# Two-stage block: scan mixing, eight-expert gated FFN, attention with routed experts

A Trainium2 kernel in raw Bass, and a series of changes to it. Each change is traced through the code, then its result is given.

The kernel handles eight sequences in four groups of two, each 512 rows held as four tiles of 128, with the first three groups in an engine `Fori` loop and the last one written out. SP loads `x` and the weights and stores the result from `ln`; Pool splits the streamed weights into high and low float32r parts; the PE multiplies in three passes, ACT evaluates the nonlinear functions and DVE normalises, routes and accumulates. Each group overlaps with the start of the next, whose normalised input, scan and first expert are begun while the current group finishes. `ln` is reused in each group for the normalised input, the normalised FFN output, the attention values and the final result. Order between engines comes from explicit semaphores, whose targets in the groups mostly take the form `g * per + n`; `stored` and `result_ready` start at 32 and 2 through increments made by SP.

## The inputs

The reference program's inputs, by name, type and shape:

~~~text
L0_attn_x: float32 [8, 256, 256]
L0_attn_W: float32 [256, 256]
L0_attn_lam_logit: float32 [4]
L0_attn_eta: float32 [4]
L0_attn_gamma: float32 [256]
L0_attn_beta: float32 [256]
L0_ffn_Wg: float32 [8, 256, 256]
L0_ffn_Wu: float32 [8, 256, 256]
L0_ffn_Wd: float32 [8, 256, 256]
L0_ffn_Ga: float32 [2, 256, 64]
L0_ffn_Gb: float32 [2, 64, 256]
L0_ffn_Ua: float32 [2, 256, 64]
L0_ffn_Ub: float32 [2, 64, 256]
L0_ffn_Da: float32 [2, 256, 64]
L0_ffn_Db: float32 [2, 64, 256]
L0_ffn_Wr: float32 [256, 8]
L0_ffn_temperature: float32 [1]
L1_attn_Wr: float32 [256, 256]
L1_attn_Wk: float32 [256, 256]
L1_attn_Wv: float32 [256, 256]
L1_attn_Wo: float32 [256, 256]
L1_attn_decay: float32 [256]
L1_attn_gn_weight: float32 [256]
L1_attn_gn_bias: float32 [256]
L1_ffn_gate_w: float32 [8, 256]
L1_ffn_expert_w: float32 [8, 256, 256]
L1_ffn_expert_b: float32 [8, 256]
~~~

## The kernel

This version passes the check below. Parts that the changes do not touch are left out, as marked.

~~~python
import math
from contextlib import ExitStack
import numpy as np
import concourse.bass as bass
from concourse import mybir
from concourse.alu_op_type import AluOpType as ALU
F32 = mybir.dt.float32
F32R = mybir.dt.float32r
I32 = mybir.dt.int32
U32 = mybir.dt.uint32
ACT = mybir.ActivationFunctionType
AX = mybir.AxisListType
P = 128
BATCH, TIME, D = 8, 256, 256
E = 8
RANK = 64
LORA = 6
KC = D // P
GB = 2
GT = GB * TIME
TILES = GT // P
GROUPS = BATCH // GB
FIRST_GROUP = 0
SCANS = 4
PAIRS = E // 2
STAGES = 2
ZW = D + E
LN_EPS = 1e-5
GN_EPS = 1e-5
CENTER = 1.0 / math.e
LOWER = 0.5 - math.log(4.0 / 3.0)
LOWER_LOGIT = math.log(LOWER / (1.0 - LOWER))
NAMES = ["mix", "gate0", "up0", "gate1", "up1", "down0", "down1"]
# ... lines 34 to 36 left out
WHERE = {name: n for n, name in enumerate(NAMES)}
FIRST = 2 * 7
PIECES = 2 * len(NAMES)
FRONT_CHAIN = 58
BACK_CHAIN = 63
class Chain:
    def __init__(self, eng, sem, per_group):
        self.eng, self.sem, self.per, self.group, self.count = eng, sem, per_group, 0, 0
    def begin(self, group):
        self.group, self.count = group, 0
    def __call__(self, instruction):
        self.count += 1
        instruction.then_inc(self.sem, 1)
        self.eng.wait_ge(self.sem, self.group * self.per + self.count)
    def end(self):
        assert self.count == self.per, (self.count, self.per)
def build(nc, x, weights, lora_gu, lora_down, router, bias, gamma_row, beta_row, lam_row,
          temp_row, channel_cols, out):
    ctx = ExitStack()
    with ctx:
        def sb(name, shape, dt=F32):
            return ctx.enter_context(nc.sbuf_tensor(name, shape, dt))
        def sem(name):
            return ctx.enter_context(nc.semaphore(name))
# ... lines 61 to 134 left out
        G0, U0, G1, U1, D0, D1, M0, M1 = [
            ctx.enter_context(nc.psum_tensor(n, [P, 512], F32))
            for n in ("G0", "U0", "G1", "U1", "D0", "D1", "M0", "M1")]
        GU = [G0, U0, G1, U1]
        DN = [D0, D1]
        MT = [M0, M1]
        Z = [M0, M1, G1, U1]
        LORA_PS = [G0, U0, G1, U1, D0, D1]
# ... lines 143 to 150 left out
        x_loaded = sem("x_loaded")
        stored = sem("stored")
        const_made = sem("const_made")
        lam_tanh = sem("lam_tanh")
# ... lines 155 to 160 left out
        piece_hi = sem("piece_hi")
        piece_ready = sem("piece_ready")
        chain_setup = sem("chain_setup")
        chain_front = sem("chain_front")
# ... lines 165 to 196 left out
        r_ready = sem("r_ready")
        att_out = sem("att_out")
        moments_ready = sem("moments_ready")
        moments_ps = sem("moments_ps")
        gain_ready = sem("gain_ready")
        normed = sem("normed")
        att_hi_ready = sem("att_hi_ready")
        att_lo_ready = sem("att_lo_ready")
        y_ps = sem("y_ps")
        y_added = sem("y_added")
        proj_ps = sem("proj_ps")
        result_ready = sem("result_ready")
        def at(g, per, n):
            return g * per + n
        def w_at(tile, name, k, cols=slice(0, D)):
            if name == "mix":
                return (mixw_hi if tile is w_hi else mixw_lo)[:, k, cols]
            return tile[:, WHERE[name] - 1, k, cols]
        block = ctx.enter_context(nc.Block())
        @block.sync
        def _(sp):
            def load_x(g):
                rows = x[bass.ds(g * GT, GT), :]
                sp.dma_start(xres[:, :, :], rows.rearrange("(t p) d -> p t d", p=P)).then_inc(x_loaded, 16)
            def load_first(n):
                if n >= TILES:
                    sp.wait_ge(first_lo, n - TILES + 1)
                sp.dma_start(acc[:, n % TILES, :], weights[n, :, :]).then_inc(first_loaded[n % TILES], 16)
            def load_stage(n, slot, used):
                if used is not None:
                    sp.wait_ge(piece_ready, used)
                sp.dma_start(stage[:, slot, :], weights[bass.ds(n, 1), :, :].rearrange("a p d -> p (a d)"))\
                    .then_inc(stage_loaded[slot], 16)
            sp.sem_inc(stored, 32)
            sp.sem_inc(result_ready, 2)
            load_x(0)
            for n in range(TILES):
                load_first(n)
            for s in range(STAGES):
                load_stage(FIRST + s, s, None)
            for n in range(TILES, 8):
                load_first(n)
            sp.wait_ge(xT_ps, 2)
            sp.dma_start(ln[0:RANK, :, :], lora_down[:, :, :]).then_inc(lora_down_loaded, 16)
            for n in range(8, FIRST):
                load_first(n)
            with sp.Fori(1, (PIECES - FIRST) // STAGES) as i:
                for s in range(STAGES):
                    load_stage(i * STAGES + FIRST + s, s, i * STAGES - STAGES + s + 1)
            sp.wait_ge(piece_ready, PIECES - FIRST - 1)
            sp.dma_start(bias_w, bias[:, :]).then_inc(bias_loaded, 16)
            def group(g, nxt):
                if nxt is not None:
                    sp.wait_ge(down_added, at(g, 2 * E, 2))
                    load_x(nxt)
                for j in range(2):
                    sp.wait_ge(result_ready, at(g, 2, j + 1) + 2)
                    rows = out[bass.ds(g * GT + j * 2 * P, 2 * P), :]
                    sp.dma_start(rows.rearrange("(t p) d -> p t d", p=P), ln[:, 2 * j:2 * j + 2, :])\
                        .then_inc(stored, 16)
            with sp.Fori(0, GROUPS - 1) as g:
                group(g, g + 1)
            group(GROUPS - 1, None)
            sp.wait_ge(stored, 32 * GROUPS + 32)
        @block.gpsimd
        def _(pool):
            nc.gpsimd.memset(ident[:, :], 0.0).then_inc(const_made, 1)
            nc.gpsimd.iota(expert_id[:, :], pattern=[[1, E]], base=0, channel_multiplier=0,
                           allow_small_or_imprecise_dtypes=True).then_inc(const_made, 1)
            nc.gpsimd.memset(carry_gain[:, 0, :], 0.0).then_inc(const_made, 1)
            pool.wait_ge(const_made, 3)
            nc.gpsimd.affine_select(out=ident[:, :], in_=ident[:, :], compare_op=ALU.not_equal, fill=1.0,
                                    base=0, pattern=[[-1, P]], channel_multiplier=1).then_inc(const_made, 1)
            nc.gpsimd.affine_select(out=carry_gain[:, 0, :], in_=carry_gain[:, 0, :],
                                    compare_op=ALU.not_equal, fill=1.0, base=0, pattern=[[-1, TIME]],
                                    channel_multiplier=1).then_inc(const_made, 1)
            def add_beta(g):
                pool.wait_ge(xn_ready, at(g, 1, 1))
                for t in range(TILES):
                    last = nc.gpsimd.tensor_tensor(xres[:, t, :], xres[:, t, :], beta[:, :], ALU.add)
                last.then_inc(beta_added, 1)
            pool.wait_ge(const_loaded, 16 * 5)
            add_beta(0)
            half_hi = w_hi[:, :, :, :].rearrange("p m k d -> p (m k d)")
            half_lo = w_lo[:, :, :, :].rearrange("p m k d -> p (m k d)")
            with pool.Fori(0, (PIECES - FIRST) // STAGES) as i:
                for s in range(STAGES):
                    col = i * (STAGES * D) + (FIRST - KC + s) * D
                    pool.wait_ge(stage_loaded[s], i * 16 + 16)
                    nc.gpsimd.tensor_copy(half_hi[:, bass.ds(col, D)], stage[:, s, :]).then_inc(piece_hi, 1)
                    pool.wait_ge(piece_hi, i * STAGES + s + 1)
                    nc.gpsimd.tensor_tensor(half_lo[:, bass.ds(col, D)], stage[:, s, :],
                                            half_hi[:, bass.ds(col, D)].bitcast(F32), ALU.subtract)\
                        .then_inc(piece_ready, 1)
            pool.wait_ge(piece_ready, PIECES - FIRST)
            nc.gpsimd.memset(mean_w, 1.0 / P).then_inc(mean_w_made, 1)
            def att_low(g):
                for c in range(KC):
                    pool.wait_ge(att_hi_ready, at(g, KC, c + 1))
                    nc.gpsimd.tensor_tensor(att_lo[:, c, :], ln[:, 2 * c:2 * c + 2, :].rearrange("p b t -> p (b t)"),
                                            att_hi[:, c, :].bitcast(F32), ALU.subtract).then_inc(att_lo_ready, 1)
            with pool.Fori(0, GROUPS - 1) as g:
                add_beta(g + 1)
                att_low(g)
            att_low(GROUPS - 1)
        @block.tensor
        def _(pe):
            def need(name):
                n = 2 * WHERE[name] + 2
                if n <= FIRST:
                    pe.wait_ge(first_lo, n)
                else:
                    pe.wait_ge(piece_ready, n - FIRST)
            def passes(out_ap, pairs, first=True, last=True):
                n = 0
                for a_hi, a_lo, b_hi, b_lo in pairs:
                    for a, b in ((a_hi, b_hi), (a_hi, b_lo), (a_lo, b_hi)):
                        ins = nc.tensor.matmul(out_ap, a, b, start=(first and n == 0),
                                               stop=(last and n == 3 * len(pairs) - 1))
                        n += 1
                return ins
            def lora(i, src, row):
                a, b = src[row:row + RANK, 2 * (i % 2), :], src[row:row + RANK, 2 * (i % 2) + 1, :]
                for k in range(KC):
                    ins = nc.tensor.matmul(LORA_PS[i][:, k * D:(k + 1) * D], a[:, k * P:(k + 1) * P], b,
                                           start=True, stop=True)
                ins.then_inc(lora_ps, 1)
            def transpose_x(g):
                pe.wait_ge(xn_ready, at(g, 1, 1))
                for k in range(KC):
                    for t in range(TILES):
                        ins = nc.tensor.transpose(MT[k][:, t * P:(t + 1) * P], ln[:, t, k * P:(k + 1) * P],
                                                  ident[:, :])
                    ins.then_inc(xT_ps, 1)
            def scan_input(g):
                pe.wait_ge(xT_lo_ready, at(g, KC, KC))
                for t in range(TILES):
                    cols = slice(t * P, (t + 1) * P)
                    passes(Z[t][:, 0:ZW], [(xT_hi[:, k, cols], xT_lo[:, k, cols], mixw_hi[:, k, :], mixw_lo[:, k, :])
                                           for k in range(KC)]).then_inc(z_ps, 1)
            def scan(g):
                pe.wait_ge(z_lo_ready, at(g, TILES, TILES))
                now = (toep_hi[:, 0:P], toep_lo[:, 0:P])
                before = (toep_hi[:, P:TIME], toep_lo[:, P:TIME])
                passes(D0[:, :], [(*now, mid_hi[:, 1, 0, :], mid_lo[:, 1, 0, :])]).then_inc(h_ps, 1)
                passes(D1[:, :], [(*before, mid_hi[:, 1, 0, :], mid_lo[:, 1, 0, :]),
                                  (*now, mid_hi[:, 1, 1, :], mid_lo[:, 1, 1, :])]).then_inc(h_ps, 1)
            def gate_up(g, e):
                for q in range(4):
                    c, up = q // 2, q % 2
                    if e:
                        pe.wait_ge(mid_ready if up else silu_ready, at(g, 2 * E, 2 * (e - 1) + c + 1))
                    name = f"{'up' if up else 'gate'}{e}"
                    if c == 0:
                        need(name)
                    passes(GU[q][:, :], [(w_at(w_hi, name, k, slice(c * P, (c + 1) * P)),
                                          w_at(w_lo, name, k, slice(c * P, (c + 1) * P)),
                                          xT_hi[:, k, :], xT_lo[:, k, :]) for k in range(KC)])\
                        .then_inc(gu_ps, 1)
            def down(g, e):
                need(f"down{e}")
                pe.wait_ge(mid_lo_ready, at(g, 2 * E, 2 * e + 2))
                for t in range(TILES):
                    if t % 2 == 0 and e:
                        pe.wait_ge(down_added, at(g, 2 * E, 2 * (e - 1) + t // 2 + 1))
                    cols = slice(t * P, (t + 1) * P)
                    ins = passes(DN[t // 2][:, (t % 2) * D:(t % 2 + 1) * D],
                                 [(mid_hi[:, e % 2, k, cols], mid_lo[:, e % 2, k, cols],
                                   w_at(w_hi, f"down{e}", k), w_at(w_lo, f"down{e}", k)) for k in range(KC)])
                    if t % 2:
                        ins.then_inc(down_ps, 1)
            def transpose_y(g):
                pe.wait_ge(yn_ready, at(g, 1, 1))
                for k in range(KC):
                    for t in range(TILES):
                        ins = nc.tensor.transpose(MT[k][:, t * P:(t + 1) * P], ln[:, t, k * P:(k + 1) * P],
                                                  ident[:, :])
                    ins.then_inc(yT_ps, 1)
            def logits(g):
                pe.wait_ge(yT_lo_ready, at(g, KC, KC))
                for t in range(TILES):
                    cols = slice(t * P, (t + 1) * P)
                    ins = passes(M1[:, t * E:(t + 1) * E],
                                 [(yT_hi[:, k, cols], yT_lo[:, k, cols], gatew_hi[:, k, :], gatew_lo[:, k, :])
                                  for k in range(KC)])
                ins.then_inc(logit1_ps, 1)
# ... lines 383 to 393 left out
            def expert_pair(g, job):
# ... lines 395 to 400 left out
                else:
                    pe.wait_ge(y_added, at(g, 16, job - 3))
                cols = slice(t * P, (t + 1) * P)
                first = WHERE[f"expert{2 * pair}"] - 1
# ... lines 405 to 408 left out
            def moments(g, step):
                pe.wait_ge(mean_w_made, 1)
                pe.wait_ge(moments_ready, at(g, 2, step + 1))
                src = mv_g[:, :, 0] if step == 0 else spread_g[:, :]
                nc.tensor.matmul(M1[:, 4 * step:4 * step + GB], mean_w, src, start=True, stop=True)\
                    .then_inc(moments_ps, 1)
            def transpose_gates(g):
                pe.wait_ge(gates_ready, at(g, 1, 1))
                for t in range(TILES):
                    ins = nc.tensor.transpose(M0[0:E, t * P:(t + 1) * P], gates[:, t, :], ident[:, :])
                ins.then_inc(gatesT_ps, 1)
            def project_o(g):
                need("o")
                pe.wait_ge(bias_loaded, 16)
                pe.wait_ge(gatesT_ready, at(g, 1, 1))
                pe.wait_ge(att_lo_ready, at(g, KC, KC))
                for t in range(TILES):
                    cols = slice(t * P, (t + 1) * P)
                    o = DN[t // 2][:, (t % 2) * D:(t % 2 + 1) * D]
                    nc.tensor.matmul(o, gatesT[:, cols], bias_w, start=True, stop=False)
                    ins = passes(o, [(att_hi[:, k, cols], att_lo[:, k, cols], w_at(w_hi, "o", k),
                                      w_at(w_lo, "o", k)) for k in range(KC)], first=False)
                    if t % 2:
                        ins.then_inc(proj_ps, 1)
            pe.wait_ge(lora_gu_loaded, 16)
            for i in range(4):
                lora(i, mid[:, :, :].rearrange("p k (h d) -> p (k h) d", h=2), RANK * (i // 2))
            pe.wait_ge(const_made, 5)
            transpose_x(0)
            pe.wait_ge(lora_down_loaded, 16)
            for i in range(4, LORA):
                lora(i, ln, 0)
            need("mix")
            pe.wait_ge(setup_done, 1)
            pe.wait_ge(lora_added, 8)
            scan_input(0)
            pe.wait_ge(lora_added, 2 * LORA)
            scan(0)
            gate_up(0, 0)
            def group(g, nxt):
                for e in range(1, E):
                    if e == 1:
                        pe.wait_ge(result_ready, at(g, 2, 0) + 2)
                        pe.wait_ge(scan_added, at(g, 1, 1))
                    gate_up(g, e)
                    down(g, e - 1)
                    if e == E - 1 and nxt is not None:
                        transpose_x(nxt)
                down(g, E - 1)
                pe.wait_ge(silu_ready, at(g, 2 * E, 2 * E))
                pe.wait_ge(mid_ready, at(g, 2 * E, 2 * E))
                if nxt is not None:
                    scan_input(nxt)
                    gate_up_first(nxt)
                transpose_y_after(g, nxt)
                if nxt is not None:
                    pe.wait_ge(down_added, at(g, 2 * E, 2 * E))
                    scan(nxt)
                logits(g)
                if nxt is not None:
                    pe.wait_ge(silu_ready, at(nxt, 2 * E, 2))
                    pe.wait_ge(mid_ready, at(nxt, 2 * E, 2))
                project_rkv(g)
                for job in range(16):
                    expert_pair(g, job)
                    if job == 5:
                        moments(g, 0)
                    if job == 8:
                        moments(g, 1)
                    if job == 11:
                        transpose_gates(g)
                if nxt is not None:
                    pe.wait_ge(scan_added, at(nxt, 1, 1))
                else:
                    pe.wait_ge(down_added, at(g, 2 * E, 2 * E))
                project_o(g)
            def gate_up_first(g):
                for q in range(4):
# ... lines 487 to 494 left out
            def transpose_y_after(g, nxt):
                if nxt is not None:
                    pe.wait_ge(z_lo_ready, at(nxt, TILES, TILES))
                transpose_y(g)
            with pe.Fori(0, GROUPS - 1) as g:
                group(g, g + 1)
            group(GROUPS - 1, None)
        @block.scalar
        def _(act):
            def copy(o, i):
                return nc.scalar.activation(o, i, ACT.Copy)
# ... lines 506 to 521 left out
                copy(o, acc[:, n % TILES, :]).then_inc(first_hi, 1)
            def x_high(g):
                for k in range(KC):
                    act.wait_ge(xT_ps, at(g, KC, k + 1))
                    copy(xT_hi[:, k, :], MT[k][:, :]).then_inc(xT_hi_ready, 1)
            def z_high(g, tiles):
                for n, t in tiles:
                    act.wait_ge(z_ps, at(g, TILES, t + 1))
                    copy(z_hi[:, t % 2, t // 2, :], Z[t][:, 0:D]).then_inc(z_hi_ready, 1)
            def silu(g, e, c):
                act.wait_ge(gu_ps, at(g, 4 * E, 4 * e + 2 * c + 1))
                if g is not FIRST_GROUP or e:
                    act.wait_ge(mid_lo_ready, at(g, 2 * E, 2 * (e - 1) + c + 1 if e else 0))
                nc.scalar.activation(mid[:, c, :], GU[2 * c][:, :], ACT.Silu).then_inc(silu_ready, 1)
            def mid_high(g, e, c):
                act.wait_ge(mid_ready, at(g, 2 * E, 2 * e + c + 1))
                copy(mid_hi[:, e % 2, c, :], mid[:, c, :]).then_inc(mid_hi_ready, 1)
            def route(g):
                act.wait_ge(z_lo_ready, at(g, TILES, TILES))
                nc.scalar.activation(th0[:, :, :], logit0[:, :, :], ACT.Tanh, scale=0.5).then_inc(route_act, 1)
                act.wait_ge(route_dve, at(g, 1, 1))
                nc.scalar.activation(th_e[:, 0, :, :], dist[:, :, :], ACT.Tanh, scale=-1.0 / (2 * 0.1))\
                    .then_inc(route_act, 1)
                nc.scalar.activation(th_e[:, 1, :, :], dist[:, :, :], ACT.Tanh, scale=-1.0 / (2 * 0.3))\
                    .then_inc(route_act, 1)
            for n in range(KC):
                first_high(n)
            x_high(0)
            for n in range(KC, FIRST):
                first_high(n)
            act.wait_ge(setup_done, 1)
            act.dma_start(gamma[:, :], gamma_row[:, :].partition_broadcast(P)).then_inc(gamma_loaded, 16)
            z_high(0, [(0, 2), (1, 3), (2, 0), (3, 1)])
            silu(FIRST_GROUP, 0, 0)
            silu(FIRST_GROUP, 0, 1)
            for c in range(KC):
                mid_high(0, 0, c)
            route(0)
            def group(g, nxt):
                for e in range(1, E):
                    silu(g, e, 0)
                    silu(g, e, 1)
                    for c in range(KC):
                        mid_high(g, e, c)
                if nxt is not None:
                    x_high(nxt)
                    z_high(nxt, [(0, 2), (1, 3), (2, 0), (3, 1)])
                    silu(nxt, 0, 0)
                    silu(nxt, 0, 1)
                    mid_high(nxt, 0, 0)
                for k in range(KC):
                    act.wait_ge(yT_ps, at(g, KC, k + 1))
                    copy(yT_hi[:, k, :], MT[k][:, :]).then_inc(yT_hi_ready, 1)
                if nxt is not None:
                    mid_high(nxt, 0, 1)
                act.wait_ge(gap_ready, at(g, 1, 1))
                nc.scalar.activation(th1[:, :], gap[:, :], ACT.Tanh, scale=0.5).then_inc(th1_ready, 1)
                for c in range(KC):
                    act.wait_ge(rkv_ps, at(g, 6, 3 * c + 1))
                    act.wait_ge(mid_lo_ready, at(nxt, 2 * E, c + 1) if nxt is not None
                                else at(g, 2 * E, 2 * E))
                    nc.scalar.activation(mid[:, c, :], GU[2 * c][:, :], ACT.Tanh, scale=0.5)\
                        .then_inc(r_ready, 1)
                act.wait_ge(gain_ready, at(g, 1, 1))
                for c in range(KC):
                    for b in range(GB):
                        nc.scalar.activation(att[:, c, b, :], att[:, c, b, :], ACT.Identity,
                                             scale=gain_g[:, c, b:b + 1], bias=shift_g[:, c, b:b + 1])\
                            .then_inc(normed, 1)
                for c in range(KC):
                    act.wait_ge(normed, at(g, 4, GB * (c + 1)))
                    copy(att_hi[:, c, :], ln[:, 2 * c:2 * c + 2, :].rearrange("p b t -> p (b t)"))\
                        .then_inc(att_hi_ready, 1)
                act.wait_ge(gatesT_ps, at(g, 1, 1))
                copy(gatesT, M0[0:E, :]).then_inc(gatesT_ready, 1)
                if nxt is not None:
                    route(nxt)
            with act.Fori(0, GROUPS - 1) as g:
                group(g, g + 1)
            group(GROUPS - 1, None)
        @block.vector
        def _(dve):
# ... lines 604 to 606 left out
            back = Chain(dve, chain_back, BACK_CHAIN)
            def carry_wait():
                v.memset(carrier[:, :], 0.0)
            def rsqrt(link, y, var, eps, n):
# ... lines 611 to 619 left out
            def norm_stats(link, tiles, stats, mv, rstd):
                for t in range(TILES):
                    ins = v.bn_stats(stats[:, t, :], tiles[t])
                link(ins)
                carry_wait()
                for t in range(TILES):
                    ins = v.bn_aggr(mv[:, t, :], stats[:, t, :])
                link(ins)
                rsqrt(link, rstd[:, :], mv[:, :, 1], LN_EPS, TILES)
            def low(o, i, hi):
                return v.tensor_tensor(o, i, hi.bitcast(F32), ALU.subtract)
            def x_norm(g):
                front.begin(g)
                dve.wait_ge(x_loaded, at(g, 16, 16))
                norm_stats(front, [xres[:, t, :] for t in range(TILES)], stats0, mv0, rstd0)
                for t in range(TILES):
                    ins = v.tensor_scalar(ln[:, t, :], xres[:, t, :], mv0[:, t, 0:1], rstd0[:, t:t + 1],
                                          ALU.subtract, ALU.mult)
                ins.then_inc(xn_ready, 1)
            def x_low(g):
                for k in range(KC):
                    dve.wait_ge(xT_hi_ready, at(g, KC, k + 1))
                    low(xT_lo[:, k, :], MT[k][:, :], xT_hi[:, k, :]).then_inc(xT_lo_ready, 1)
            def z_low(g, tiles):
                for n, t in tiles:
                    dve.wait_ge(z_hi_ready, at(g, TILES, n + 1))
                    v.tensor_scalar(logit0[:, t, :], Z[t][:, D:ZW], inv_temp[:, 0:1], None, ALU.mult)
                    low(z_lo[:, t % 2, t // 2, :], Z[t][:, 0:D], z_hi[:, t % 2, t // 2, :])\
                        .then_inc(z_lo_ready, 1)
            def scan_norm(g):
                dve.wait_ge(h_ps, at(g, 2, 2))
                tiles = [DN[t % 2][:, (t // 2) * D:(t // 2 + 1) * D] for t in range(TILES)]
                norm_stats(front, tiles, stats_h, mv_h, rstd_h)
                for t in range(TILES):
                    ins = v.scalar_tensor_tensor(tiles[t], tiles[t], mv_h[:, t, 0:1], gamma[:, :],
                                                 ALU.subtract, ALU.mult)
                front(ins)
                dve.wait_ge(beta_added, at(g, 1, 1))
                for t in range(TILES):
                    ins = v.scalar_tensor_tensor(xres[:, t, :], tiles[t], rstd_h[:, t:t + 1], xres[:, t, :],
                                                 ALU.mult, ALU.add)
                ins.then_inc(scan_added, 1)
            def top_two(link, values):
                carry_wait()
                for t in range(TILES):
                    ins = v.max(top_v[:, t, :], values[:, t, :])
                link(ins)
                carry_wait()
                for t in range(TILES):
                    ins = v.max_index(top_i[:, t, :], top_v[:, t, :], values[:, t, :])
                link(ins)
                link(v.tensor_copy(top_f[:, :, :], top_i[:, :, 0:2]))
                link(v.tensor_tensor(picked[:, :, :, :],
                                     expert_id[:, :].unsqueeze(1).unsqueeze(1).broadcast_to([P, TILES, 2, E]),
                                     top_f[:, :, :].unsqueeze(3).broadcast_to([P, TILES, 2, E]), ALU.is_equal))
            def per_tile(a):
                return a.unsqueeze(2).broadcast_to([P, TILES, E])
            def route_start(g):
                dve.wait_ge(z_lo_ready, at(g, TILES, TILES))
                front(v.tensor_scalar(zone[:, :, :], logit0[:, :, :], LOWER_LOGIT, None, ALU.is_ge))
                front(v.scalar_tensor_tensor(zone[:, :, :], logit0[:, :, :], 0.0, zone[:, :, :],
                                             ALU.is_le, ALU.mult))
            def route_middle(g):
                dve.wait_ge(route_act, at(g, 3, 1))
                front(v.tensor_scalar(dist[:, :, :], th0[:, :, :], 0.5, 0.5 - CENTER, ALU.mult, ALU.add))
                v.scalar_tensor_tensor(dist[:, :, :], dist[:, :, :], -1.0, dist[:, :, :], ALU.mult, ALU.max)\
                    .then_inc(route_dve, 1)
            def route_end(g):
                dve.wait_ge(route_act, at(g, 3, 3))
                front(v.tensor_scalar(den_e[:, :, :, :], th_e[:, :, :, :], -1.0, 1.0, ALU.mult, ALU.add))
                front(v.reciprocal(den_e[:, :, :, :], den_e[:, :, :, :]))
                front(v.scalar_tensor_tensor(th_e[:, :, :, :].rearrange("p a t e -> p (a t e)"),
                                             th_e[:, :, :, :].rearrange("p a t e -> p (a t e)"), 1.0,
                                             den_e[:, :, :, :].rearrange("p a t e -> p (a t e)"),
                                             ALU.add, ALU.mult))
                w, fall = th_e[:, 0, :, :], th_e[:, 1, :, :]
                front(v.tensor_tensor(w, w, zone[:, :, :], ALU.mult))
# ... lines 697 to 701 left out
                def norm(row):
                    front(v.tensor_reduce(sums[:, :], row, AX.X, ALU.add))
                    front(v.tensor_scalar(sums[:, :], sums[:, :], 1e-8, None, ALU.max))
                    front(v.reciprocal(sums[:, :], sums[:, :]))
                norm(fall)
                front(v.tensor_tensor(sums[:, :], sums[:, :], none_in[:, :], ALU.mult))
                front(v.tensor_tensor(fall, fall, per_tile(sums[:, :]), ALU.mult))
                front(v.tensor_scalar(none_in[:, :], none_in[:, :], -1.0, 1.0, ALU.mult, ALU.add))
                front(v.tensor_tensor(w, w, per_tile(none_in[:, :]), ALU.mult))
                front(v.tensor_tensor(w, w, fall, ALU.add))
                norm(w)
                front(v.tensor_tensor(weight0[:, :, :], w, per_tile(sums[:, :]), ALU.mult))
                front.end()
            def mid_mul(g, e):
                for c in range(KC):
                    dve.wait_ge(silu_ready, at(g, 2 * E, 2 * e + c + 1))
                    dve.wait_ge(gu_ps, at(g, 4 * E, 4 * e + 2 * c + 2))
                    v.tensor_tensor(mid[:, c, :], mid[:, c, :], GU[2 * c + 1][:, :], ALU.mult)\
                        .then_inc(mid_ready, 1)
            def mid_low(g, e):
                for c in range(KC):
                    dve.wait_ge(mid_hi_ready, at(g, 2 * E, 2 * e + c + 1))
                    low(mid_lo[:, e % 2, c, :], mid[:, c, :], mid_hi[:, e % 2, c, :]).then_inc(mid_lo_ready, 1)
            def down_add(g, e):
                for t in range(TILES):
                    if t % 2 == 0:
                        dve.wait_ge(down_ps, at(g, 2 * E, 2 * e + t // 2 + 1))
                    ins = v.scalar_tensor_tensor(acc[:, t, :], DN[t // 2][:, (t % 2) * D:(t % 2 + 1) * D],
                                                 weight0[:, t, e:e + 1], (acc if e else xres)[:, t, :],
                                                 ALU.mult, ALU.add)
                    if t % 2:
                        ins.then_inc(down_added, 1)
            def y_norm(g, last):
                back.begin(g)
                dve.wait_ge(down_added, at(g, 2 * E, 2 * E))
                if last:
                    dve.wait_ge(stored, at(g, 32, 32))
                norm_stats(back, [acc[:, t, :] for t in range(TILES)], stats1, mv1, rstd1)
                for t in range(TILES):
                    ins = v.tensor_scalar(ln[:, t, :], acc[:, t, :], mv1[:, t, 0:1], rstd1[:, t:t + 1],
                                          ALU.subtract, ALU.mult)
                ins.then_inc(yn_ready, 1)
            def y_low(g):
                for k in range(KC):
                    dve.wait_ge(yT_hi_ready, at(g, KC, k + 1))
                    low(yT_lo[:, k, :], MT[k][:, :], yT_hi[:, k, :]).then_inc(yT_lo_ready, 1)
            def gates_start(g):
                dve.wait_ge(logit1_ps, at(g, 1, 1))
                v.tensor_copy(logit1[:, :, :].rearrange("p t e -> p (t e)"), M1[:, 0:TILES * E])\
                    .then_inc(logit1_read, 1)
                dve.wait_ge(logit1_read, at(g, 1, 1))
                top_two(back, logit1)
                v.tensor_tensor(gap[:, :], top_v[:, :, 0], top_v[:, :, 1], ALU.subtract).then_inc(gap_ready, 1)
            def gates_end(g):
                dve.wait_ge(th1_ready, at(g, 1, 1))
                v.tensor_scalar(top_w[:, :, 0], th1[:, :], 0.5, 0.5, ALU.mult, ALU.add)
                back(v.tensor_scalar(top_w[:, :, 1], th1[:, :], -0.5, 0.5, ALU.mult, ALU.add))
                back(v.tensor_tensor(picked[:, :, :, :], picked[:, :, :, :],
                                     top_w[:, :, :].unsqueeze(3).broadcast_to([P, TILES, 2, E]), ALU.mult))
                v.tensor_tensor(gates[:, :, :], picked[:, :, 0, :], picked[:, :, 1, :], ALU.add)\
                    .then_inc(gates_ready, 1)
                dve.wait_ge(gates_ready, at(g, 1, 1))
            def attention(g, c):
                dve.wait_ge(rkv_ps, at(g, 6, 3 * c + 2))
                back(v.tensor_tensor(att[:, c, :, :], GU[2 * c + 1][:, :].rearrange("p (b t) -> p b t", b=GB),
                                     carry_gain[:, c, :].unsqueeze(1).broadcast_to([P, GB, TIME]), ALU.mult))
                dve.wait_ge(rkv_ps, at(g, 6, 3 * c + 3))
                back(v.tensor_tensor(att[:, c, :, :], att[:, c, :, :],
                                     MT[c][:, :].rearrange("p (b t) -> p b t", b=GB), ALU.mult))
                for b in range(GB):
# ... lines 772 to 782 left out
            def moments_start(g):
                carry_wait()
                v.bn_aggr(mv_g[:, 0, :], stats_g[:, 0, :])
                v.bn_aggr(mv_g[:, 1, :], stats_g[:, 1, :]).then_inc(moments_ready, 1)
                dve.wait_ge(moments_ready, at(g, 2, 1))
            def moments_middle(g):
                dve.wait_ge(moments_ps, at(g, 2, 1))
                back(v.tensor_copy(mean_g[:, :], M1[:, 0:GB]))
                back(v.tensor_tensor(spread_g[:, :], mv_g[:, :, 0], mean_g[:, :], ALU.subtract))
                back(v.tensor_tensor(spread_g[:, :], spread_g[:, :], spread_g[:, :], ALU.mult))
                v.tensor_tensor(spread_g[:, :], spread_g[:, :], mv_g[:, :, 1], ALU.add)\
                    .then_inc(moments_ready, 1)
# ... lines 795 to 803 left out
            def pair_add(g, job):
                pair, t = job // TILES, job % TILES
                dve.wait_ge(y_ps, at(g, 16, job + 1))
                for i in range(2):
                    if i:
                        back(ins)
                    ins = v.scalar_tensor_tensor(acc[:, t, :], GU[job % 4][:, i * D:(i + 1) * D],
                                                 gates[:, t, 2 * pair + i:2 * pair + i + 1], acc[:, t, :],
                                                 ALU.mult, ALU.add)
                ins.then_inc(y_added, 1)
            def result(g):
                dve.wait_ge(y_added, at(g, 16, 16))
                for t in range(TILES):
                    if t % 2 == 0:
# ... lines 818 to 820 left out
                    if t % 2:
                        ins.then_inc(result_ready, 1)
            def make_scan_matrix():
                dve.wait_ge(lam_tanh, 1)
# ... lines 825 to 850 left out
            def split_routers():
                dve.wait_ge(const_loaded, 16 * 5)
                setup(v.reciprocal(inv_temp[:, :], temp[:, :]))
                for n, (hi, lo) in enumerate(((mixw_hi[:, :, D:ZW], mixw_lo[:, :, D:ZW]),
                                              (gatew_hi[:, :, :], gatew_lo[:, :, :]))):
                    setup(v.tensor_copy(hi, router_raw[:, n, :, :]))
                    setup(low(lo, router_raw[:, n, :, :], hi))
            def add_lora(n):
                dve.wait_ge(first_loaded[n % TILES], 16 * (n // TILES + 1))
                dve.wait_ge(lora_ps, n // 2)
                v.tensor_tensor(acc[:, n % TILES, :], acc[:, n % TILES, :],
                                LORA_PS[n // 2 - 1][:, (n % 2) * D:(n % 2 + 1) * D], ALU.add)\
                    .then_inc(lora_added, 1)
            def first_low(n):
                dve.wait_ge(first_hi, n + 1)
                if n < KC:
                    o, hi = mixw_lo[:, n, 0:D], mixw_hi[:, n, 0:D]
                else:
                    o, hi = w_lo[:, n // 2 - 1, n % 2, :], w_hi[:, n // 2 - 1, n % 2, :]
                low(o, acc[:, n % TILES, :], hi).then_inc(first_lo, 1)
            x_norm(0)
            for n in range(KC):
                first_low(n)
            split_routers()
            x_low(0)
            for n in range(KC, FIRST):
                add_lora(n)
                if n > KC:
                    first_low(n - 1)
            first_low(FIRST - 1)
            make_scan_matrix()
            make_carry_gain()
            z_low(0, [(0, 2), (1, 3), (2, 0), (3, 1)])
            route_start(0)
            mid_mul(0, 0)
            mid_low(0, 0)
            dve.wait_ge(gamma_loaded, 16)
            scan_norm(0)
            route_middle(0)
            route_end(0)
            def group(g, nxt):
                for e in range(1, E):
                    mid_mul(g, e)
                    mid_low(g, e)
                    down_add(g, e - 1)
                    if e == E - 3 and nxt is not None:
                        dve.wait_ge(stored, at(g, 32, 32))
                        x_norm(nxt)
                if nxt is not None:
                    x_low(nxt)
                down_add(g, E - 1)
                if nxt is not None:
                    z_low(nxt, [(0, 2), (1, 3)])
                y_norm(g, nxt is None)
                if nxt is not None:
                    z_low(nxt, [(2, 0), (3, 1)])
                    mid_mul(nxt, 0)
                y_low(g)
                if nxt is not None:
                    mid_low(nxt, 0)
                gates_start(g)
                attention(g, 0)
                gates_end(g)
                attention(g, 1)
                moments_start(g)
                for job in range(16):
                    pair_add(g, job)
                    if job == 4 and nxt is not None:
                        scan_norm(nxt)
                    if job == 5:
                        moments_middle(g)
                    if job == 8:
                        moments_end(g)
                    if job == 9 and nxt is not None:
                        route_start(nxt)
                back.end()
                if nxt is not None:
                    route_middle(nxt)
                result(g)
                if nxt is not None:
                    route_end(nxt)
            with dve.Fori(0, GROUPS - 1) as g:
                group(g, g + 1)
            group(GROUPS - 1, None)
def kernel(L0_attn_x, L0_attn_W, L0_attn_lam_logit, L0_attn_eta, L0_attn_gamma, L0_attn_beta, L0_ffn_Wg,
           L0_ffn_Wu, L0_ffn_Wd, L0_ffn_Ga, L0_ffn_Gb, L0_ffn_Ua, L0_ffn_Ub, L0_ffn_Da, L0_ffn_Db, L0_ffn_Wr,
# ... lines 937 to 946 left out
    weights = np.ascontiguousarray(
        np.stack([mats[n] for n in NAMES]).reshape(PIECES, P, D))
    def factors(pairs):
        return np.stack([m for first, second in pairs for m in (a(first).T, a(second))], axis=1)
# ... lines 951 to 971 left out
    args = [nc.dram_tensor(k, v.shape, mybir.dt.from_np(v.dtype), kind="ExternalInput").ap()
            for k, v in arrays.items()]
    out = nc.dram_tensor("out", (BATCH * TIME, D), F32, kind="ExternalOutput").ap()
# ... lines 975 to 978 left out
~~~

## The check

Each version is built for the chip and then run in the instruction-level simulator with its race detector on. The run must end, and the outputs must be finite and agree with the reference within bounds. A version can fail by a data race (a PSUM bank conflict among them), a semaphore race, a deadlock, NaN or inf, wrong values, a read of memory that it has not written, or a refusal by the build. The simulator fills memory that was never written with NaN and refuses most reads of bytes that still belong to an earlier tile.

## Change 1, to the kernel above

~~~diff
--- before.py
+++ after.py
@@ -250,7 +250,7 @@
                     sp.wait_ge(down_added, at(g, 2 * E, 2))
                     load_x(nxt)
                 for j in range(2):
-                    sp.wait_ge(result_ready, at(g, 2, j + 1) + 2)
+                    sp.wait_ge(result_ready, at(g, 2, j + 1))
                     rows = out[bass.ds(g * GT + j * 2 * P, 2 * P), :]
                     sp.dma_start(rows.rearrange("(t p) d -> p t d", p=P), ln[:, 2 * j:2 * j + 2, :])\
                         .then_inc(stored, 16)
@@ -735,7 +735,7 @@
                 back.begin(g)
                 dve.wait_ge(down_added, at(g, 2 * E, 2 * E))
                 if last:
-                    dve.wait_ge(stored, at(g, 32, 32))
+                    dve.wait_ge(stored, at(g, 32, 0))
                 norm_stats(back, [acc[:, t, :] for t in range(TILES)], stats1, mv1, rstd1)
                 for t in range(TILES):
                     ins = v.tensor_scalar(ln[:, t, :], acc[:, t, :], mv1[:, t, 0:1], rstd1[:, t:t + 1],
~~~

The SP wait on `result_ready` before each output DMA and the last group's wait on `stored` in `y_norm` are both lowered, by 2 and by 32, while the initial increments stay. Two things are to be checked: whether each output DMA reads `ln` only after `result` of the same group has written those rows, and whether `y_norm` overwrites `ln` only after the previous group's stores have read it.

`sp.sem_inc(result_ready, 2)` runs on SP ahead of every output DMA, and `result` adds 2 per group. In group 0 the two waits now ask for 1 and 2, which the initial 2 already meets. Both output DMAs therefore follow directly on `load_x(1)`, which waits only for `down_added` 2, the end of `down_add(0, 0)`. `result(0)` comes far later in the DVE's stream, so the DMAs read `ln` before it holds group 0's rows.

The DVE meanwhile goes on to `e == E - 3`, waits for `stored` at `at(0, 32, 32)`, which is 32, and enters `x_norm(1)`, which writes every `ln[:, t, :]`. The initial increment alone meets 32; the first early DMA signals its end by raising `stored` to 48. Nothing orders that write after that read, so `ln` has a data race.

In `y_norm` the last group waits for `at(3, 32, 0)`, 96: the initial 32 plus groups 0 and 1, without group 2. That is a second fault, but group 0 reaches `x_norm(1)` long before.

Verdict: it fails with a data race.

Result: the version failed with a data race.

~~~text
RaceCondition: Single-core race (core 0)
WRITE(ln) without proper synchronization with prior op READ(ln) that updates stored to 48, but this WRITE only waited on stored >= 32. The prior op is SDMA packets on HWDGE queue of SP (qSPDynamicHW) engines 0,1,2,3,4,5,6,7,8,9,10,11,12,13,14,15 (#78 on engine 0).
Prior Instruction I-142 :  SP DMACopy out=[dt.float32@out_set:R[SP_tmp_140][[256, 128], [32768, 2], [1, 256]], R64[SP_bcreg1_lo:SP_bcreg1_hi]] in=[dt.float32@ln_set:[[1024, 128], [256, 2], [1, 256]], R64[SP_bcreg1_lo:SP_bcreg1_hi]] queue=qSPDynamicHW mode=Copy oob_is_err=True cce_op=AluOpType.bypass single_packet=False ant_dge_precooked=True  update:S[stored]+=16
[cut]
~~~

## Change 2, to the kernel above

~~~diff
--- before.py
+++ after.py
@@ -227,8 +227,6 @@
                     sp.wait_ge(piece_ready, used)
                 sp.dma_start(stage[:, slot, :], weights[bass.ds(n, 1), :, :].rearrange("a p d -> p (a d)"))\
                     .then_inc(stage_loaded[slot], 16)
-            sp.sem_inc(stored, 32)
-            sp.sem_inc(result_ready, 2)
             load_x(0)
             for n in range(TILES):
                 load_first(n)
@@ -250,14 +248,14 @@
                     sp.wait_ge(down_added, at(g, 2 * E, 2))
                     load_x(nxt)
                 for j in range(2):
-                    sp.wait_ge(result_ready, at(g, 2, j + 1) + 2)
+                    sp.wait_ge(result_ready, at(g, 2, j + 1))
                     rows = out[bass.ds(g * GT + j * 2 * P, 2 * P), :]
                     sp.dma_start(rows.rearrange("(t p) d -> p t d", p=P), ln[:, 2 * j:2 * j + 2, :])\
                         .then_inc(stored, 16)
             with sp.Fori(0, GROUPS - 1) as g:
                 group(g, g + 1)
             group(GROUPS - 1, None)
-            sp.wait_ge(stored, 32 * GROUPS + 32)
+            sp.wait_ge(stored, 32 * GROUPS)
         @block.gpsimd
         def _(pool):
             nc.gpsimd.memset(ident[:, :], 0.0).then_inc(const_made, 1)
@@ -448,8 +446,9 @@
             def group(g, nxt):
                 for e in range(1, E):
                     if e == 1:
-                        pe.wait_ge(result_ready, at(g, 2, 0) + 2)
+                        pe.wait_ge(y_added, at(g, 16, 0))
                         pe.wait_ge(scan_added, at(g, 1, 1))
+                        pe.wait_ge(result_ready, at(g, 2, 0))
                     gate_up(g, e)
                     down(g, e - 1)
                     if e == E - 1 and nxt is not None:
@@ -660,7 +659,6 @@
                                                  ALU.mult, ALU.add)
                 ins.then_inc(scan_added, 1)
             def top_two(link, values):
-                carry_wait()
                 for t in range(TILES):
                     ins = v.max(top_v[:, t, :], values[:, t, :])
                 link(ins)
@@ -735,7 +733,7 @@
                 back.begin(g)
                 dve.wait_ge(down_added, at(g, 2 * E, 2 * E))
                 if last:
-                    dve.wait_ge(stored, at(g, 32, 32))
+                    dve.wait_ge(stored, at(g, 32, 0))
                 norm_stats(back, [acc[:, t, :] for t in range(TILES)], stats1, mv1, rstd1)
                 for t in range(TILES):
                     ins = v.tensor_scalar(ln[:, t, :], acc[:, t, :], mv1[:, t, 0:1], rstd1[:, t:t + 1],
@@ -894,7 +892,7 @@
                     mid_low(g, e)
                     down_add(g, e - 1)
                     if e == E - 3 and nxt is not None:
-                        dve.wait_ge(stored, at(g, 32, 32))
+                        dve.wait_ge(stored, at(g, 32, 0))
                         x_norm(nxt)
                 if nxt is not None:
                     x_low(nxt)
~~~

The initial increments of `stored` and `result_ready` are removed, their waits are lowered to match, the PE gains a wait on `y_added`, and `top_two` loses its first `carry_wait()`. Two things are to be checked: whether every wait on `stored` and `result_ready` still stands for the same stores and results, and whether the first `v.max` reads `logit1` only after its copy has completed.

Both counters now start at 0; a group adds 2 to `result_ready` and 32 to `stored`. SP's output DMAs wait for 2g + 1 and 2g + 2, the two increments of `result(g)`. At `e == E - 3` the DVE waits for 32g, all stores of earlier groups; `y_norm(3, True)` waits for 96, groups 0 to 2; the closing 128 is four groups. The PE waits for `result_ready` 2g, both results of every earlier group. Each target fell by exactly what its counter lost. The added `y_added` 16g counts 16 `pair_add` jobs per earlier group, all ahead of `result` on the DVE, so it can be met.

`gates_start` attaches `logit1_read` to the copy into `logit1`, then waits for `at(g, 1, 1)` before `top_two`. The Trainium skill's PSUM page says an increment on an engine instruction fires on its completion. The removed `carry_wait()` wrote only `carrier`; the wait now holds the first `v.max` itself, and the FIFO queue keeps the others behind it. `carry_wait()` never went through `link`, so `BACK_CHAIN` still counts 63.

Verdict: it passes the check.

Result: the version passed the check.

## Change 3, on top of change 2

~~~diff
--- before.py
+++ after.py
@@ -286,7 +286,6 @@
                     nc.gpsimd.tensor_tensor(half_lo[:, bass.ds(col, D)], stage[:, s, :],
                                             half_hi[:, bass.ds(col, D)].bitcast(F32), ALU.subtract)\
                         .then_inc(piece_ready, 1)
-            pool.wait_ge(piece_ready, PIECES - FIRST)
             nc.gpsimd.memset(mean_w, 1.0 / P).then_inc(mean_w_made, 1)
             def att_low(g):
                 for c in range(KC):
@@ -551,11 +550,11 @@
             act.wait_ge(setup_done, 1)
             act.dma_start(gamma[:, :], gamma_row[:, :].partition_broadcast(P)).then_inc(gamma_loaded, 16)
             z_high(0, [(0, 2), (1, 3), (2, 0), (3, 1)])
+            route(0)
             silu(FIRST_GROUP, 0, 0)
             silu(FIRST_GROUP, 0, 1)
             for c in range(KC):
                 mid_high(0, 0, c)
-            route(0)
             def group(g, nxt):
                 for e in range(1, E):
                     silu(g, e, 0)
@@ -659,6 +658,7 @@
                                                  ALU.mult, ALU.add)
                 ins.then_inc(scan_added, 1)
             def top_two(link, values):
+                carry_wait()
                 for t in range(TILES):
                     ins = v.max(top_v[:, t, :], values[:, t, :])
                 link(ins)
~~~

The Pool's wait on `piece_ready` before the `mean_w` memset is removed, `route(0)` moves ahead of the first `silu` calls, and `top_two` regains its first `carry_wait()`. Two things are to be checked: whether the last `half_lo` subtraction is done with any bytes `mean_w` occupies when the memset writes, and whether the DVE can raise the `route_dve` that `route(0)` awaits before any `silu` runs.

`piece_ready` counts `half_lo` subtractions, each the last read of a `stage` slot. With `STAGES` 2, slot 0 is finished at `PIECES - FIRST - 1` and slot 1 at `PIECES - FIRST`. SP guards `bias_w` by the first count, and the version it starts from guarded `mean_w` by the second: these unsubscripted names must then be views of slots 0 and 1. The last wait before the memset is now on `piece_hi`, which covers the `half_hi` copy but not the subtraction after it. The memset writes `stage` slot 1 unordered with that read: a data race. By the Trainium skill's GPSIMD page each core finishes its share of one instruction before the next, on the same partitions, so a chip would not be harmed by this write.

`route(0)` waits for `route_dve` 1, raised in `route_middle(0)`. On the DVE that lies behind `mid_mul(0, 0)`, which waits for `silu_ready` 1 from the `silu` now queued behind `route(0)`. ACT and DVE block each other. Pool and SP need nothing from beyond that circle to reach the memset, so the race is met before the machine stands still.

Verdict: it fails with a data race.

Result: the version failed with a data race.

~~~text
RaceCondition: Single-core race (core 0)
WRITE(stage) without proper synchronization with prior op READ(stage) which is Pool instruction #134, but this WRITE is only synchronized with Pool instructions through #133.
Prior Instruction I-214 :  PL TensorTensor out=[dt.float32r@w_lo_set:R[Pool_tmp_215][[18432, 128], [1, 256]]] in=[dt.float32@stage_set+256:[[512, 128], [1, 256]], dt.float32@w_hi_set:R[Pool_tmp_209][[18432, 128], [1, 256]]] op=AluOpType.subtract  update:S[piece_ready]++1
Current Instruction I-219 :  PL Memset out=[dt.float32@stage_set+256:[[512, 128], [1, 128]]] mode=Const constant=1006632960  update:S[mean_w_made]++1
~~~
